# A change to a kernel

A Trainium2 kernel in raw Bass. Each change is traced through the code before it is run; then its result is given, and at the end why.

## The inputs

From the reference program:

~~~python
kernel_name = 'mk_gnn_preln_d2_gnn_r8_59b4fa'
~~~

The reference program's inputs, by name, type and shape:

~~~text
x: float32 [6250, 128]
src: int32 [106250]
dst: int32 [106250]
edge_type_16: int32 [106250]
L0_gnn_W1: float32 [128, 128]
L0_gnn_b1: float32 [128]
L0_gnn_W2: float32 [128, 128]
L0_gnn_b2: float32 [128]
L1_gnn_edge_emb_W: float32 [16, 32]
L1_gnn_msg_W: float32 [128, 160]
L1_gnn_msg_b: float32 [128]
L1_gnn_upd_W: float32 [128, 128]
L1_gnn_upd_b: float32 [128]
L1_gnn_ln_g: float32 [128]
L1_gnn_ln_b: float32 [128]
~~~

## The kernel

This version passes the check below. Parts that the changes do not touch are left out, as marked.

~~~python
import concourse.bass as bass
from concourse import mybir
from contextlib import ExitStack
from collections import namedtuple
P = 128
C = 8
GE = C * P
GROUPS_STEP = 4
STEPS_MAIN = 13
BLOCK_C = GROUPS_STEP * C
GROUPS = 2 * STEPS_MAIN * GROUPS_STEP
Early = namedtuple("Early", "start v blocks groups first")
def gnn_program(nc, N, x, src, dst, first_dst, etype_cols, etype, W1T, b1, W2T, b2, embT, msgWT, msg_b,
# ... lines 14 to 21 left out
    F = x.shape[1]
    TILES = x.shape[0] // P
# ... lines 24 to 26 left out
    LAYERS = 3
    B = STEPS_MAIN
    NB = (B + 4, B + 4, B)
    OFF = (0, NB[0], NB[0] + NB[1])
    SORTED = max(NB)
    EXTRA = SORTED - B
    FIRST = tuple(n * GROUPS_STEP for n in NB)
    NG = tuple(GROUPS - f for f in FIRST)
    GOFF = (0, NG[0], NG[0] + NG[1])
# ... lines 36 to 42 left out
        at = sum(map(len, UNITS))
        UNITS.append(range(at, at + (7 if len(UNITS) < 4 else 6)))
    U, J = len(UNITS), 7
    assert sum(map(len, UNITS)) == BUCKETS and U % 2 == 0
    assert BLOCK_C == 32 and TILES == 49
    assert N + WIN_G <= COLS and N - 1 + WIN_B <= COLS
# ... lines 49 to 52 left out
    assert WIN_B == DIGIT * DIGIT
# ... lines 54 to 60 left out
        at = sum(map(len, PAIR_UNITS))
        PAIR_UNITS.append(range(at, at + (4 if len(PAIR_UNITS) < 4 else 3)))
    PAIR = 2 * U
    PAIRED = NB[1] // 2 * PAIR
    assert PAIR_UNITS[-1][0] >= TILES - 1 and PAIR_UNITS[-1][-1] - SPILL + 1 >= PAIR_UNITS[-1][0]
    assert len(PAIR_UNITS) == PAIR and sum(map(len, PAIR_UNITS)) == BUCKETS
    NEAR_HALVES = ((0, 4), (4, 3))
    ctx = ExitStack()
    with ctx:
# ... lines 70 to 80 left out
        near_tab = nc.dram_tensor("near_tab", (NB[0], P, BUCKETS, WIN_B), bf16, kind="Internal").ap()
# ... lines 82 to 152 left out
        htab = sb("htab", [P, TILES, K3 * F], bf16)
# ... lines 154 to 213 left out
        earlier = take([P, BC, TP], fp16, 2)
# ... lines 215 to 237 left out
        banks = ctx.enter_context(nc.psum_tensor("banks", [P, 8, 512], fp32))
# ... lines 239 to 253 left out
        y_ps = [banks[:, 2 + k, :].rearrange("p (t f) -> p t f", f=F) for k in range(2)]
# ... lines 255 to 284 left out
        group_added = sem("group_added")
# ... lines 286 to 335 left out
        y_made = sem("y_made")
        y_read = sem("y_read")
# ... lines 338 to 342 left out
        first_part = sem("first_part")
        rest_made = sem("rest_made")
        second_part = sem("second_part")
# ... lines 346 to 370 left out
        NV = len(UNITS_POST)
# ... lines 372 to 396 left out
        class Count:
            def __init__(self, eng, layer, b, first):
                self.K = b + OFF[layer]
# ... lines 400 to 402 left out
            def unit(self, u, last_step=False, since=0):
                return self(U, u + 1 - (U if last_step else 0) - OFF[since] * U)
            def before(self, times=1):
                return self(times, 0)
        def tiles_of(v):
            i, h = UNITS_POST[v]
            return range(i * STEP + HALVES[h][0], i * STEP + sum(HALVES[h]))
        def in_unit(v):
            return slice(tiles_of(v)[0], tiles_of(v)[-1] + 1)
# ... lines 412 to 416 left out
        part = lambda k: slice(k * F, (k + 1) * F)
        GROUP_HOT = (0, 2, 4, 6)
        def place(layer, k):
            return (k + 1) * NB[layer] * U // NG[layer] - 1
        PLACES = [[place(layer, k) for k in range(NG[layer])] for layer in range(LAYERS)]
        def group_at(layer, at):
            return PLACES[layer].index(at) if at in PLACES[layer] else None
        class Group:
            def __init__(self, layer, k):
                self.k, self.n, self.g = k, GOFF[layer] + k, FIRST[layer] + k
# ... lines 427 to 434 left out
        def added_with(b):
            return min(2 * (b // 2 + 1), NB[1])
        def early_units(layer):
            half = node_of(FIRST[layer])
            ready = []
            for v in range(NV):
                begin, end = tiles_of(v)[0] * P, (tiles_of(v)[-1] + 1) * P + MARGIN
                if end <= half:
                    blocks = [b for b in range(NB[layer]) if node_of(b * GROUPS_STEP) >= end]
                    ready += [((added_with(b - 1) if layer == 1 else b) * U + 1, v, b, 0) for b in blocks[:1]]
                elif begin >= half + MARGIN:
                    groups = [k for k in range(NG[layer]) if node_of(FIRST[layer] + k) >= end]
                    ready += [(PLACES[layer][k - 1] + 2, v, 0, k) for k in groups[:1]]
            units = []
            for start, v, b, k in sorted(ready):
                if layer == 1:
                    start, first = max([start] + [e.start + APART for e in units[-1:]]), None
                    if start + later(12) >= NB[layer] * U:
                        continue
                else:
                    free = max([0] + [e.first + 2 for e in units[-1:]])
                    first = [at >= start for at in PLACES[layer][free:]].index(True) + free
                    if first + 1 >= NG[layer]:
                        continue
                    start = PLACES[layer][first + 1]
                    if start + 6 >= NB[layer] * U:
                        continue
                units.append(Early(start, v, b, k, first))
            return units
        EARLY = (None, early_units(1), early_units(2))
# ... lines 465 to 470 stand in the diff
            for i, e in enumerate(EARLY[2]):
                if k - e.first in (0, 1):
                    return i, k - e.first
            return None
        def halves_before(k):
            return sum(2 if k > e.first + 1 else 1 if k > e.first else 0 for e in EARLY[2])
        def half_tiles(i, half):
            t = tiles_of(EARLY[2][i].v)
            return t[0:2] if half == 0 else t[2:]
        def at_least(layer):
            low = [0] * GROUPS
            for e in EARLY[layer]:
                end = (tiles_of(e.v)[-1] + 1) * P
                for b in range(NB[layer]):
                    if e.groups == 0 and b >= e.blocks:
                        low[b * GROUPS_STEP] = max(low[b * GROUPS_STEP], end)
                for k in range(NG[layer]):
                    if k >= e.groups:
                        low[FIRST[layer] + k] = max(low[FIRST[layer] + k], end)
            return low
# ... lines 491 to 499 left out
        r_of = lambda i: r_e[i % 2] if i < NE[1] else r_t[i - NE[1]]
        o_of = lambda i: o_e[i % 2] if i < NE[1] else o_t[i - NE[1]]
        LAST = tuple(n * U for n in NB)
# ... lines 503 to 507 left out
        def near_stores(k):
            return 16 * len(range(k, NB[0] * U, NEAR_SLOTS))
        AGAIN = (0, 21, 12)
        AGAIN_AT = (0, 0, AGAIN[1] * NE[1])
        ADD_AT = [min([k for k in range(NG[2]) if PLACES[2][k] >= e.start + 9] + [NG[2] - 1]) for e in EARLY[2]]
        LOAD_AT = [max(PLACES[2][e.first] - 4, EARLY[2][i - 3].start + 13 if i >= 3 else 0) for i, e in enumerate(EARLY[2])]
        assert all(at <= PLACES[2][e.first] for at, e in zip(LOAD_AT, EARLY[2]))
        @block.sync
        def _(sp):
# ... lines 517 to 541 left out
            def store_first(i):
                for h in range(2):
                    sp.wait_ge(parts_ready[h], i + 1)
                    sp.dma_start(tab_v[0][:, tiles(i, h), :], htab[:, tiles(i, h), :]).then_inc(stored[h], 16)
            def store_tables(layer):
                for v in range(NV):
                    h = UNITS_POST[v][1]
                    sp.wait_ge(parts_ready[h], layer * STEPS + v // 2 + 1)
                    sp.dma_start(tab_v[layer][:, in_unit(v), :], htab[:, in_unit(v), :]).then_inc(stored[h], 16)
            def store_h2(i):
                v = ORDER[1][i]
# ... lines 553 to 557 left out
                sp.dma_start(h2_tab[:, in_unit(v), :], rows_[:, 0:len(tiles_of(v)), :]).then_inc(h2_stored[i % 2], 16)
            def store_y(i):
                v = ORDER[1][i]
                sp.wait_ge(y_read, i + 1)
                sp.dma_start(tab_v[2][:, in_unit(v), :], o_of(i)[:, 0:len(tiles_of(v)), :]).then_inc(y_stored[i % 2], 16)
            def store_parts(i):
                v = ORDER[1][i]
                sp.wait_ge(third_part, i + 1)
                sp.dma_start(parts_tab[:, in_unit(v), :], parts_e[i % 2][:, 0:len(tiles_of(v)), :]).then_inc(parts_stored[i % 2], 16)
# ... lines 567 to 573 left out
            def load_h2(i):
                v = ORDER[2][i]
                if i >= 3:
                    sp.wait_ge(out_stored[i % 3], 16 * (i // 3))
                sp.dma_start(z_e[i % 3][:, 0:len(tiles_of(v)), :], h2_tab[:, in_unit(v), :]).then_inc(h2_loaded[i % 3], 16)
            def store_out(i):
                v = ORDER[2][i]
                sp.wait_ge(out_ready, i + 1)
                sp.dma_start(out_v[:, in_unit(v), :], z_e[i % 3][:, 0:len(tiles_of(v)), :]).then_inc(out_stored[i % 3], 16)
# ... lines 583 to 600 left out
            def load_near(n):
                if n >= NB[1] * U:
                    return
                if n >= RING:
                    sp.wait_ge(unit_summed, OFF[1] * U + n - RING + 1)
# ... lines 606 to 613 left out
            for layer in range(LAYERS):
# ... lines 615 to 638 left out
                unrolled(NB[layer], step)
# ... lines 640 to 655 left out
                if layer == 1:
                    for at in range(LAST[1], LAST[1] + later(16) + 1):
                        early_stores(at)
                    sp.wait_ge(far_known, 1)
                    with sp.If(sp.value_load(flag[0:1, 0:1], min_val=0, max_val=P) > 0):
# ... lines 661 to 665 left out
                        for i, e in enumerate(EARLY[1]):
# ... lines 667 to 669 left out
                            sp.dma_start(xres[:, in_unit(e.v), :], x_v[:, in_unit(e.v), :]).then_inc(again_in, 16)
                            sp.wait_ge(again, AGAIN[1] * (i + 1))
                            sp.dma_start(h2_tab[:, in_unit(e.v), :], h2_e[0][:, 0:n, :]).then_inc(again_stored, 16)
                            sp.dma_start(tab_v[2][:, in_unit(e.v), :], o_e[0][:, 0:n, :]).then_inc(again_stored, 16)
                            sp.dma_start(parts_tab[:, in_unit(e.v), :], parts_e[0][:, 0:n, :]).then_inc(again_stored, 16)
# ... lines 675 to 677 left out
                    sp.wait_ge(unit_summed, U * (OFF[1] + NB[1]))
                    sp.wait_ge(sums_ready, 2)
                    for e in EARLY[1]:
                        sp.dma_start(htab[:, in_unit(e.v), :], parts_tab[:, in_unit(e.v), :]).then_inc(parts_loaded, 16)
# ... lines 682 to 688 left out
            for at in range(LAST[2], LAST[2] + 13):
# ... lines 690 to 692 left out
            with sp.If(sp.value_load(flag[0:1, 0:1], min_val=0, max_val=P) > 0):
                sp.wait_ge(block_added, OFF[2] + NB[2])
# ... lines 695 to 703 left out
                for i, e in enumerate(EARLY[2]):
                    n = len(tiles_of(e.v))
                    sp.dma_start(own[:, 0:n, :], h2_tab[:, in_unit(e.v), :]).then_inc(again_in, 16)
                    sp.wait_ge(again, AGAIN_AT[2] + AGAIN[2] * (i + 1))
                    sp.dma_start(out_v[:, in_unit(e.v), :], own[:, 0:n, :]).then_inc(again_stored, 16)
# ... lines 709 to 717 left out
        def _(pool):
# ... lines 719 to 740 left out
            nc.gpsimd.affine_select(out=digit_mask[:, :, :], in_=digit_mask[:, :, :], compare_op=ALU.not_equal, fill=1.0,
                                    base=0, pattern=[[-1, DIGIT], [0, DIGIT]], channel_multiplier=1).then_inc(consts, 1)
            nc.gpsimd.affine_select(out=ident[:, :], in_=ident[:, :], compare_op=ALU.not_equal, fill=1.0,
                                    base=0, pattern=[[-1, P]], channel_multiplier=1).then_inc(consts, 1)
            nc.gpsimd.affine_select(out=below[:, :], in_=below[:, :], compare_op=ALU.is_gt, fill=0.0,
                                    base=0, pattern=[[1, P]], channel_multiplier=-1).then_inc(consts, 1)
            def second_of_unit(v):
                pool.wait_ge(rest_made, v + 1)
                nc.gpsimd.tensor_copy(htab[:, in_unit(v), part(1)], r_u[v % SLOTS][:, 0:len(tiles_of(v)), :])\
                    .then_inc(second_part, 1)
            def clear_sums(layer):
                for i, v in enumerate(ORDER[1] if layer == 1 else range(NV)):
                    own = tiles_of(v)
                    if layer == 0 and i >= 3:
                        second_of_unit(i - 3)
                    if layer == 1:
                        pool.wait_ge(sums_ready, 2)
                    pool.wait_ge(products_done, layer * NV + i + 1)
                    nc.gpsimd.memset(agg[:, own[0] * P:(own[-1] + 1) * P], 0.0).then_inc(sums_cleared, 1)
                nc.gpsimd.memset(agg[:, TILES * P:], 0.0).then_inc(sums_cleared, 1)
# ... lines 761 to 766 stand in the diff
                        pool.wait_ge(y_stored[k], 16 * len(range(k, NV, 2)))
                    return
                for h in range(2):
                    pool.wait_ge(stored[h], 16 * STEPS * (layer + 1))
            def gather(layer, to, cols, done):
                for c in range(C):
                    nc.gpsimd.indirect_dma_start(
                        out=to[:, c, :], out_offset=None, in_=tab[layer],
                        in_offset=bass.IndirectOffsetOnAxis(ap=cols[:, c:c + 1], axis=0)).then_inc(done, 16)
            for k, values in enumerate((LOW, HIGH)):
                for own, value in runs(values):
                    last = nc.gpsimd.memset(limits[:, k, own], float(value))
            last.then_inc(limits_made, 1)
            for i in range(STEPS):
                for h in range(2):
                    pool.wait_ge(rest_h[h], i + 1)
                    nc.gpsimd.tensor_copy(htab[:, tiles(i, h), part(1)], rslot[h]).then_inc(second_h[h], 1)
                for h in range(2):
                    pool.wait_ge(second_h[h], i + 1)
                    nc.gpsimd.tensor_tensor(htab[:, tiles(i, h), part(2)], rslot[h], htab[:, tiles(i, h), part(1)], ALU.subtract)\
                        .then_inc(parts_ready[h], 1)
            def add_rows(z, v):
                n = len(tiles_of(v))
                return nc.gpsimd.tensor_tensor(z[:, 0:n, :], z[:, 0:n, :], xres[:, in_unit(v), :], ALU.add)
            def last_sum(i):
                pool.wait_ge(z_scaled, i + 1)
                pool.wait_ge(x_biased, NV)
                add_rows(z_e[i % 3], ORDER[2][i]).then_inc(out_ready, 1)
            for layer in range(LAYERS):
                to = rows_f if layer == 2 else rows
                for k in range(NG[layer]):
# ... lines 798 to 834 left out
        def _(act):
# ... lines 836 to 846 left out
            def first_parts(i, h, layer, what, value):
                what.then_inc(h_ready[h], 1)
                act.wait_ge(h_ready[h], i * 2 + (layer * 2 * STEPS + 1))
                nc.scalar.activation(htab[:, tiles(i, h), part(0)], value[h], ACT.Copy).then_inc(h_ready[h], 1)
            x_tiles = lambda j, t: xres[:, t, :]
            def make_rows():
                act.wait_ge(code_T_stored, 32 * B)
                for v in range(NV + 1):
                    if v < NV:
                        act.wait_ge(rinv_ready, 1 if v < 2 else 2)
                        act.wait_ge(products_done, v + 1)
                        if v >= SLOTS:
                            act.wait_ge(rest_made, v - SLOTS + 1)
# ... lines 860 to 863 left out
                    if v > 0:
                        act.wait_ge(rows_scaled, v)
                        nc.scalar.activation(htab[:, in_unit(v - 1), part(0)], h_u[(v - 1) % SLOTS][:, 0:len(tiles_of(v - 1)), :],
                                             ACT.Copy).then_inc(first_part, 1)
            def standard_deviation(layer, i):
                own = in_unit(ORDER[layer][i])
                act.wait_ge(stats_known, (layer - 1) * NV + i + 1)
                nc.scalar.activation(std[:, own], var[:, own], ACT.Sqrt, bias=eps[:, 0:1]).then_inc(std_known, 1)
            def relu_rows(i, to):
                for j, t in enumerate(tiles_of(ORDER[1][i])):
# ... lines 874 to 883 left out
            def source_turned(i):
                n = len(tiles_of(ORDER[1][i])) * P
                act.wait_ge(turn_done, i + 1)
                if i >= 2:
                    act.wait_ge(y_made, i - 1)
                ps = early_turn_ps if i < NE[1] else turn_ps[(i - NE[1]) % 2]
                nc.scalar.activation(turned[i % 2][:, 0:n], ps[:, 0:n], ACT.Copy).then_inc(turn_read, 1)
            def source_products(i):
                n = len(tiles_of(ORDER[1][i]))
                act.wait_ge(y_made, i + 1)
                if 2 <= i < NE[1]:
                    act.wait_ge(y_stored[i % 2], 16 * (i // 2))
                    act.wait_ge(rest_made, NV + i - 1)
                ps = early_y_ps if i < NE[1] else y_ps[(i - NE[1]) % 2]
                nc.scalar.activation(o_of(i)[:, 0:n, :], ps[:, 0:n, :], ACT.Copy).then_inc(y_read, 1)
            def parts_of(i):
                v = ORDER[1][i]
                return parts_e[i % 2][:, 0:len(tiles_of(v)), :] if i < NE[1] else htab[:, in_unit(v), :]
            def source_first(i):
                n = len(tiles_of(ORDER[1][i]))
                act.wait_ge(y_read, i + 1)
                if 2 <= i < NE[1]:
                    act.wait_ge(parts_stored[i % 2], 16 * (i // 2))
                nc.scalar.activation(parts_of(i)[:, :, part(0)], o_of(i)[:, 0:n, :], ACT.Copy).then_inc(first_part, 1)
            def source_second(i):
                n = len(tiles_of(ORDER[1][i]))
                act.wait_ge(rest_made, NV + i + 1)
                nc.scalar.activation(parts_of(i)[:, :, part(1)], r_of(i)[:, 0:n, :], ACT.Copy).then_inc(second_part, 1)
            def early_sources(at):
                for i, e in enumerate(EARLY[1]):
# ... lines 914 to 919 left out
                    if at == e.start + later(9):
                        source_products(i)
                        source_first(i)
                    if at == e.start + later(11):
                        source_second(i)
            def sources_again():
                for i, e in enumerate(EARLY[1]):
                    n = len(tiles_of(e.v))
                    first = AGAIN[1] * i
                    own = in_unit(e.v)
                    act.wait_ge(again, first + 7)
                    nc.scalar.activation(std[:, own], var[:, own], ACT.Sqrt, bias=eps[:, 0:1]).then_inc(again, 1)
                    act.wait_ge(again, first + 10)
                    relu_rows(i, h_e[0]).then_inc(again, 1)
                    act.wait_ge(again, first + 14)
                    nc.scalar.activation(turned[0][:, 0:n * P], early_turn_ps[:, 0:n * P], ACT.Copy).then_inc(again, 1)
                    act.wait_ge(again, first + 16)
                    nc.scalar.activation(o_e[0][:, 0:n, :], early_y_ps[:, 0:n, :], ACT.Copy).then_inc(again, 1)
                    act.wait_ge(again, first + 17)
                    nc.scalar.activation(parts_e[0][:, 0:n, part(0)], o_e[0][:, 0:n, :], ACT.Copy).then_inc(again, 1)
# ... lines 940 to 946 stand in the diff
                        source_rows(s - 1)
                    if NE[1] <= s - 2 < NV:
# ... lines 949 to 957 stand in the diff
                                                scale=rstd[2][:, t:t + 1])
                return last
            def last_rows(i):
                act.wait_ge(norm_known, NV + i + 1)
                unit_rows(i, z_e[i % 3]).then_inc(normalised, 1)
            def early_last(at):
                for i, e in enumerate(EARLY[2]):
                    if at == e.start + 3:
                        standard_deviation(2, i)
                    if at == e.start + 5:
                        last_rows(i)
            def last_again():
                for i, e in enumerate(EARLY[2]):
                    first = AGAIN_AT[2] + AGAIN[2] * i
                    own = in_unit(e.v)
                    act.wait_ge(again, first + 6)
                    nc.scalar.activation(std[:, own], var[:, own], ACT.Sqrt, bias=eps[:, 0:1]).then_inc(again, 1)
                    act.wait_ge(again, first + 9)
                    unit_rows(i, z_again).then_inc(again, 1)
            def tail_last():
# ... lines 978 to 1010 left out
            for layer in range(LAYERS):
# ... lines 1012 to 1031 left out
                unrolled(NB[layer], step)
# ... lines 1033 to 1050 left out
        def _(pe):
            def mm(to, left, right, start=True, stop=True):
                return nc.tensor.matmul(to, left, right, start=start, stop=stop)
            def window_sum(layer, s):
                to = sum_ps[s if layer else 0]
                for c in range(C):
# ... lines 1057 to 1059 left out
                    for k in range(K3):
                        last = mm(to, rows[s][:, c, part(k)], hot_b[s][:, c, :],
# ... lines 1062 to 1111 left out
            def near_sum(to, from_, first, u, buckets):
                for j in buckets:
                    t = UNITS[u][j]
                    for k in range(K3):
                        last = mm(to, htab[:, row_tile(first, t), part(k)], from_[:, j, :],
# ... lines 1117 to 1127 left out
            def pick(c, u, j):
# ... lines 1129 to 1132 left out
                for k in range(K3):
                    mm(to, left, htab[:, tile, part(k)], k == 0, False)
# ... lines 1135 to 1138 left out
            def unit_products(layer, i, ps):
                for j, t in enumerate(tiles_of(ORDER[layer][i])):
                    last = mm(ps[:, j, :], agg[:, nodes_of(t)], (None, w2, wu)[layer][:, :])
                return last
            def unit_turns(i, ps, rows_):
                for j, _ in enumerate(tiles_of(ORDER[1][i])):
                    last = nc.tensor.transpose(ps[:, j * P:(j + 1) * P], rows_[:, j, :], ident[:, :])
                return last
            def unit_y(i, ps, turned_):
                for j, _ in enumerate(tiles_of(ORDER[1][i])):
                    last = mm(ps[:, j, :], turned_[:, j * P:(j + 1) * P], wm[:, :])
                return last
            def early_products(at):
                for i, e in enumerate(EARLY[1]):
                    if at == e.start:
                        if e.blocks:
                            pe.wait_ge(block_added, OFF[1] + e.blocks)
                        if e.groups:
                            pe.wait_ge(group_added, GOFF[1] + e.groups)
# ... lines 1158 to 1160 left out
                    if at == e.start + later(5):
                        pe.wait_ge(normalised, i + 1)
                        if i > 0:
                            pe.wait_ge(y_read, i)
                        unit_turns(i, early_turn_ps, h_e[i % 2]).then_inc(turn_done, 1)
                    if at == e.start + later(7):
                        pe.wait_ge(turn_read, i + 1)
                        unit_y(i, early_y_ps, turned[i % 2]).then_inc(y_made, 1)
# ... lines 1169 to 1175 left out
            for layer in range(LAYERS):
# ... lines 1177 to 1194 left out
                def near_unit(n, before, now):
                    for h in range(2):
                        if n < NB[0] * U:
# ... lines 1198 to 1200 left out
                def loaded_unit(n, firsts):
                    pair, s = divmod(n, PAIR)
                    pe.wait_ge(near_loaded[ring_slot(n)], 16 * (n // RING + 1))
                    if s == 0 and pair >= 2:
                        pe.wait_ge(block_added, OFF[1] + 2 * (pair - 1))
# ... lines 1206 to 1208 left out
                    else:
                        own = PAIR_UNITS[s]
                        for t in range(own[0], min(own[-1] + 1, TILES)):
                            for k in range(K3):
                                last = mm(to, htab[:, t, part(k)], from_[:, :, t - own[0], :],
                                          (t, k) == (0, 0), (t, k) == (TILES - 1, K3 - 1))
                        spilled = range(TILES, BUCKETS) if s == PAIR - 1 else ()
                        for b, first in enumerate(firsts):
                            for t in spilled:
                                for k in range(K3):
                                    last = mm(spill_ps[pair % 2][:, b, :], htab[:, row_tile(first, t), part(k)],
# ... lines 1220 to 1222 left out
                def step(b, first):
                    nonlocal before
                    c = Count(pe, layer, b, first)
                    if layer != 1 or b % 2 == 0:
                        firsts[:] = [pe.value_load(first_tile[0:1, bass.ds(k * GROUPS_STEP, 1)], min_val=0,
                                                   max_val=TILES - SPILL)
                                     for k in ((b, b + 1) if layer == 1 and b + 1 < NB[1] else (b,))]
                    c.first_tile = firsts[0]
                    for u in range(U):
                        k = group_at(layer, b * U + u)
# ... lines 1233 to 1255 left out
                        if k is None:
# ... lines 1257 to 1259 left out
                        if this.n > 0:
                            pe.wait_ge(group_added, this.n)
# ... lines 1262 to 1272 left out
                        if layer == 2 and unit_at(k) is not None:
                            i, half = unit_at(k)
                            if EARLY[2][i].blocks:
                                pe.wait_ge(block_added, OFF[2] + EARLY[2][i].blocks)
# ... lines 1277 to 1282 left out
                    if layer == 0 and b == NB[0] - 1:
                        near_unit(NB[0] * U, before, before)
# ... lines 1285 to 1296 left out
                unrolled(NB[layer], step)
# ... lines 1298 to 1324 left out
                                unit_turns(i, early_turn_ps, h_e[0]).then_inc(again, 1)
                                pe.wait_ge(again, first + 15)
                                unit_y(i, early_y_ps, turned[0]).then_inc(again, 1)
                weight = (w1, w2, wu)[layer]
                pe.wait_ge(sums_ready, layer + 1)
                if layer == 2:
                    for i in range(NE[2], NV):
                        unit_products(2, i, post_ps[i - NE[2]]).then_inc(products_done, 1)
                    continue
                if layer == 1:
                    for i in range(NE[1], NV):
                        unit_products(1, i, post_ps[i - NE[1]]).then_inc(products_done, 1)
                    for s in range(NE[1], NV + 1):
                        if s < NV:
                            pe.wait_ge(normalised, s + 1)
                            j = s - NE[1]
                            if j >= 2:
                                pe.wait_ge(turn_read, s - 1)
                            unit_turns(s, turn_ps[j % 2], h_of(s)).then_inc(turn_done, 1)
                        if s > NE[1]:
# ... lines 1345 to 1350 stand in the diff
                    last = mm(degree_ps[:, t:t + 1], cnt[:, nodes_of(t)], ident[:, 0:1])
                last.then_inc(degree_done, 1)
                for v in range(NV):
                    if v >= 4:
                        pe.wait_ge(rows_scaled, v - 3)
                    for j, t in enumerate(tiles_of(v)):
                        mm(post_ps[v % 4][:, j, :], agg[:, nodes_of(t)], weight[:, :], True, False)
                        last = mm(post_ps[v % 4][:, j, :], cnt[:, nodes_of(t)], b1_row[:, :], False, True)
                    last.then_inc(products_done, 1)
                    if v == 1:
                        pe.wait_ge(count_rows_in, 16)
                        pe.wait_ge(rinv_ready, 1)
                        mm(degree_ps[:, SOON:], count_rows[:, :], ident[0:TILES, SOON:TILES]).then_inc(degree_done, 1)
        @block.vector
        def _(dve):
            steps = Steps(dve)
            V = nc.vector
            def chained(*instructions):
                for make in instructions:
                    steps.done(make())
# ... lines 1371 to 1396 left out
            def rests(i, layer, value, first=False):
                for h in range(2):
# ... lines 1399 to 1401 left out
                    V.tensor_tensor(rslot[h], value[h], htab[:, tiles(i, h), part(0)], ALU.subtract).then_inc(rest_h[h], 1)
# ... lines 1403 to 1549 left out
            def sort_turned(b, n, stored_before):
                dve.wait_ge(code_T_done, n)
                if stored_before is not None:
# ... lines 1553 to 1641 left out
            def unit_x(i):
                dve.wait_ge(x_in, 16)
                steps.done(add_b2(ORDER[1][i]))
            def unit_stats(i):
                v = ORDER[1][i]
# ... lines 1647 to 1669 left out
            def unit_moments(layer, i):
                own = in_unit(ORDER[layer][i])
                steps.wait()
                steps.done(spread_of(own))
                steps.wait()
                steps.done(squares_of(own))
                steps.wait()
                variance_of(own).then_inc(stats_known, 1)
            def unit_norm(layer, i):
                own = in_unit(ORDER[layer][i])
                dve.wait_ge(std_known, (layer - 1) * NV + i + 1)
                chained(lambda: V.reciprocal(rstd[layer][:, own], std[:, own]))
                shift_of(layer, own).then_inc(norm_known, 1)
            def source_biased(i):
                v = ORDER[1][i]
                n = len(tiles_of(v))
                dve.wait_ge(normalised, i + 1)
                if i >= 2:
                    dve.wait_ge(h2_stored[i % 2], 16 * (i // 2))
                V.tensor_tensor(h2_e[i % 2][:, 0:n, :], h_e[i % 2][:, 0:n, :], all_of(upd_all, v), ALU.add).then_inc(h2_made, 1)
                V.tensor_tensor(xres[:, in_unit(v), :], xres[:, in_unit(v), :], all_of(b_all, v), ALU.add).then_inc(x_biased, 1)
# ... lines 1691 to 1701 stand in the diff
                n = len(tiles_of(ORDER[1][i]))
                dve.wait_ge(second_part, NV + i + 1)
                V.tensor_tensor(parts_of(i)[:, :, part(2)], r_of(i)[:, 0:n, :], parts_of(i)[:, :, part(1)], ALU.subtract)\
                    .then_inc(third_part, 1)
            def early_rows(at):
                for i in range(NE[1], NV):
                    if at == 40 + 8 * (i - NE[1]) + 4:
                        unit_x(i)
                for i, e in enumerate(EARLY[1]):
                    if at == e.start + later(1):
                        unit_x(i)
                    if at == e.start + later(2):
                        unit_stats(i)
                        unit_moments(1, i)
                    if at == e.start + later(4):
                        unit_norm(1, i)
                    if at == e.start + later(7):
                        source_biased(i)
                    if at == e.start + later(10):
                        source_rest(i)
                    if at == e.start + later(12):
                        source_third(i)
            def rows_again():
                for i, e in enumerate(EARLY[1]):
                    n, own = len(tiles_of(e.v)), in_unit(e.v)
# ... lines 1727 to 1752 left out
                    V.tensor_tensor(r_e[0][:, 0:n, :], o_e[0][:, 0:n, :], parts_e[0][:, 0:n, part(0)], ALU.subtract).then_inc(again, 1)
                    dve.wait_ge(again, first + 20)
                    V.tensor_tensor(parts_e[0][:, 0:n, part(2)], r_e[0][:, 0:n, :], parts_e[0][:, 0:n, part(1)], ALU.subtract)\
                        .then_inc(again, 1)
            def last_stats(i):
                dve.wait_ge(z2_made, 2 * min(i + 1, NE[2]) + max(0, i + 1 - NE[2]))
                for j, t in enumerate(tiles_of(ORDER[2][i])):
                    last = V.bn_stats(stats[:, t, :], z_e[i % 3][:, j, :])
                steps.done(last)
            def row_biased(j):
                v = TAIL[1][j]
                V.tensor_tensor(xres[:, in_unit(v), :], xres[:, in_unit(v), :], all_of(b_all, v), ALU.add).then_inc(x_biased, 1)
            def loaded_rows(i):
                v = ORDER[2][i]
# ... lines 1767 to 1770 left out
            def last_scaled(i):
                v = ORDER[2][i]
# ... lines 1773 to 1788 left out
            def last_again():
                for i, e in enumerate(EARLY[2]):
                    n, own, z = len(tiles_of(e.v)), in_unit(e.v), z_again
# ... lines 1792 to 1818 left out
            def far_edges(piece):
# ... lines 1820 to 1822 left out
                now = (NB[0] - B) * BC
# ... lines 1824 to 1881 left out
            now = (NB[0] - B) * BC
            far_n = None
            for layer in range(LAYERS):
                def window_add(at, size, ps, cps, groups, blocks, added, counted, spill=None):
                    base = dve.value_load(base_all[0:1, bass.ds(at, 1)], min_val=0, max_val=N)
                    window = bass.ds(base, size)
                    if groups:
                        dve.wait_ge(group_added, groups)
                    if blocks:
                        dve.wait_ge(block_added, blocks)
                    if spill is not None:
# ... lines 1893 to 1900 left out
                def group_add(k, blocks):
                    this = Group(layer, k)
                    dve.wait_ge(summed[this.ring], this.done)
                    slot = this.slot if layer else 0
                    window_add(this.g, WIN_G, sum_ps[slot], cnt_ps[slot], this.n, blocks, group_added, group_counted)
                    if layer == 2 and unit_at(k) is not None:
                        i, half = unit_at(k)
                        if half == 0:
                            loaded_rows(i)
                        for j, t in enumerate(half_tiles(i, half)):
                            last = add_sum(z_e[i % 3][:, 2 * half + j, :], spare_ps[j], t)
                        last.then_inc(z2_made, 1)
                def block_add(b, groups):
                    blocks = OFF[layer] + b
                    dve.wait_ge(unit_summed, (OFF[1] + added_with(b) if layer == 1 else blocks + 1) * U)
                    if layer == 0:
                        dve.wait_ge(block_counted, blocks + 1)
                        if b + 1 < B:
                            dve.wait_ge(code_T_done, b + 2)
                    ps = pair_ps[b // 2 % 2][:, b % 2, :] if layer == 1 else bsum_ps[layer][b % 2]
                    spill = spill_ps[b // 2 % 2][:, b % 2, :] if layer == 1 and b * U < PAIRED else None
                    window_add(b * GROUPS_STEP, WIN_B, ps, bcnt_ps, groups, blocks, block_added, block_counted_in, spill)
                def groups_before(at):
                    return GOFF[layer] + sum(place <= at - behind for place in PLACES[layer])
                behind = 2 if layer == 0 else 1
                cleared_at = 2 if layer == 0 else 2 + layer * (2 * STEPS + 1)
                def main(b, first):
# ... lines 1928 to 1965 left out
                    def sort_step(u):
# ... lines 1967 to 1982 left out
                        elif u == 3 and b + 1 < NB[0]:
# ... lines 1984 to 1999 left out
                        if b == NB[0] - 1 and u >= 3:
# ... lines 2001 to 2003 left out
                    for u in range(U):
                        at = b * U + u
                        hot_next, done = group_at(layer, at + 1), group_at(layer, at - behind)
                        add_at = (2, 0, 0)[layer]
                        if layer == 0 and at + 1 < NB[0] * U:
# ... lines 2009 to 2011 left out
                        if hot_next is not None:
# ... lines 2013 to 2015 left out
                        if layer == 1:
                            blocks = OFF[1] + (b // 2 * 2 if at > b // 2 * PAIR else max(b // 2 * 2 - 2, 0))
                        else:
                            blocks = OFF[layer] + (b if u > add_at else max(b - 1, 0))
                        if layer == 2 and u > 0 and u in GROUP_HOT:
                            group_rows(GROUP_HOT.index(u))
                        if done is not None:
                            if done == 0:
                                dve.wait_ge(sums_cleared, cleared_at)
                            group_add(done, blocks)
                        if layer == 1:
                            if at % PAIR == 0 and not first:
                                for k in (b - 2, b - 1):
                                    block_add(k, groups_before(at))
                        elif u == add_at and not first:
                            block_add(b - 1, groups_before(at))
                        if layer == 0:
                            sort_step(u)
                        if layer == 2 and u == 0:
                            group_rows(0)
                        if layer == 1:
                            if at in (16, 17):
                                types_of_rows(at - 16)
                            early_rows(at)
                        elif layer == 2:
# ... lines 2041 to 2050 stand in the diff
                dve.wait_ge(block_added, OFF[layer] + NB[layer])
                dve.wait_ge(block_counted_in, NB[0])
                if layer == 0:
                    dve.wait_ge(far_known, 1)
                    far_n = dve.value_load(flag[0:1, 0:1], min_val=0, max_val=P)
                with dve.If(far_n > 0):
                    ADDS = 3 * WINDOWS + 1
                    if layer == 0:
                        V.memset(cnt, 0.0).then_inc(counts_cleared, 1)
                        dve.wait_ge(counts_cleared, 1)
                    if layer == 2:
                        V.tensor_copy(far[:, extra], far_group[:, :]).then_inc(far_swapped, 1)
                        dve.wait_ge(far_swapped, 1)
                    def fb_group(g, first):
                        V.tensor_copy(fb_idx_cols[:, :], src_all[:, bass.ds(g * C, C)]).then_inc(fb_idx, 1)
                        if layer == 2:
                            dve.wait_ge(fb_types_in, g * 16 + 16)
                            make_types_hot(0).then_inc(fb_types_hot, 1)
                        dve.wait_ge(fb_gathered, g * (16 * C) + 16 * C * (layer * GROUPS + 1))
                        if layer == 2:
# ... lines 2071 to 2078 left out
                            if layer == 0:
                                make_hot(layer, 1, all_w)
                            make_hot(layer, 0, far_w[:, :]).then_inc(fb_hot, 1)
                            dve.wait_ge(fb_hot, at)
                            if layer == 0:
                                V.tensor_single_scalar(all_w, all_w, float(-P), op=ALU.add)
                            V.tensor_single_scalar(far_w[:, :], far_w[:, :], float(-P), op=ALU.add).then_inc(fb_added, 1)
                            dve.wait_ge(fb_summed, at)
                            window = bass.ds(w * P, P)
                            V.tensor_tensor(agg[:, window], agg[:, window], sum_ps[0], ALU.add).then_inc(fb_added, 1)
                            if layer == 0:
                                V.tensor_tensor(cnt[:, window], cnt[:, window], cnt_ps[0], ALU.add).then_inc(fb_added, 1)
                            else:
                                dve.engine_nop().then_inc(fb_added, 1)
                        loop(dve, WINDOWS, fb_window)
                    loop(dve, GROUPS, fb_group)
                    dve.wait_ge(fb_added, (layer + 1) * ADDS * GROUPS)
                    if layer == 1:
                        rows_again()
                        dve.wait_ge(again_stored, 48 * NE[1])
# ... lines 2099 to 2104 stand in the diff
                        dve.wait_ge(degree_done, k + 1)
                        steps.done(V.tensor_single_scalar(has[:, own], degree_ps[:, own], 1.0, op=ALU.min))
                        chained(lambda: V.tensor_single_scalar(rinv[:, own], degree_ps[:, own], 1.0, op=ALU.max))
                        V.reciprocal(rinv[:, own], rinv[:, own]).then_inc(rinv_ready, 1)
                def unit_rest(v):
                    n = len(tiles_of(v))
                    dve.wait_ge(first_part, v + 1)
                    if v >= SLOTS:
                        dve.wait_ge(parts_ready[UNITS_POST[v - SLOTS][1]], STEPS + (v - SLOTS) // 2 + 1)
                    V.tensor_tensor(r_u[v % SLOTS][:, 0:n, :], h_u[v % SLOTS][:, 0:n, :], htab[:, in_unit(v), part(0)],
                                    ALU.subtract).then_inc(rest_made, 1)
                def unit_third(v):
                    dve.wait_ge(second_part, v + 1)
                    V.tensor_tensor(htab[:, in_unit(v), part(2)], r_u[v % SLOTS][:, 0:len(tiles_of(v)), :],
                                    htab[:, in_unit(v), part(1)], ALU.subtract).then_inc(parts_ready[UNITS_POST[v][1]], 1)
                if layer == 0:
                    for k in range(NEAR_SLOTS):
                        dve.wait_ge(near_stored[k], near_stores(k))
                    for s in range(NV + 1):
                        if s < NV:
                            unit_rest(s)
                        if s > 0:
                            unit_third(s - 1)
                    continue
                if layer == 1:
                    for s in range(NE[1], NV + 1):
                        if s < NV:
                            unit_stats(s)
                            unit_moments(1, s)
                        if s > NE[1]:
# ... lines 2135 to 2140 stand in the diff
                    dve.wait_ge(third_part, NV)
                    for k in range(2):
                        dve.wait_ge(y_stored[k], 16 * len(range(k, NV, 2)))
                    continue
                for s in range(NE[2], NV + 3):
                    if s < NV:
                        i = s
                        loaded_rows(i)
                        dve.wait_ge(products_done, 2 * NV + i - NE[2] + 1)
                        for j, t in enumerate(tiles_of(ORDER[2][i])):
                            last = add_sum(z_e[i % 3][:, j, :], post_ps[i - NE[2]][:, j, :], t)
                        last.then_inc(z2_made, 1)
                        last_stats(i)
                        unit_moments(2, i)
                    if NE[2] <= s - 1 < NV:
                        unit_norm(2, s - 1)
                    if NE[2] <= s - 2 < NV:
                        last_scaled(s - 2)
def kernel(**inputs):
    import numpy as np
# ... lines 2161 to 2164 left out
    N, F = a["x"].shape
    E = a["src"].shape[0]
    assert (GROUPS - 1) * GE < E <= GROUPS * GE
# ... lines 2168 to 2197 left out
~~~

## The check

Each version is built for the chip and then run in the instruction-level simulator with its race detector on. The run must end, and the outputs must be finite and agree with the reference within bounds. A version can fail by a data race, a semaphore race, a deadlock, NaN or inf, wrong values, a read of memory that it has not written, or a refusal by the build. The simulator fills memory that was never written with NaN and refuses most reads of bytes that still belong to an earlier tile.

## Change 1, to the kernel above

~~~diff
--- before.py
+++ after.py
@@ -465,6 +465,7 @@
         NE = (0, len(EARLY[1]), len(EARLY[2]))
         TAIL = [None] + [[v for v in range(NV) if v not in [e.v for e in EARLY[layer]]] for layer in (1, 2)]
         ORDER = [None] + [[e.v for e in EARLY[layer]] + TAIL[layer] for layer in (1, 2)]
+        assert PLACES[1][-1] == NB[1] * U - 1 and PLACES[1][-2] < NB[1] * U - 1 and (GOFF[1] + NG[1] - 1) % 2 == 1
         assert len(TAIL[1]) <= 4 and len(TAIL[2]) <= 3
         z_again = z_e[(NE[2] + 2) % 3]
         def unit_at(k):
@@ -761,6 +762,14 @@
                 if layer == 0:
                     for v in range(NV - 3, NV):
                         second_of_unit(v)
+                else:
+                    for i in range(NE[1], NV):
+                        second_of_tail(i)
+            def second_of_tail(i):
+                own = in_unit(ORDER[1][i])
+                pool.wait_ge(rest_made, NV + i + 1)
+                nc.gpsimd.tensor_copy(htab[:, own, part(1)], r_of(i)[:, 0:len(tiles_of(ORDER[1][i])), :])\
+                    .then_inc(second_part, 1)
             def table_complete(layer):
                 if layer == 2:
                     for k in range(2):
@@ -940,7 +949,7 @@
                     act.wait_ge(again, first + 19)
                     nc.scalar.activation(parts_e[0][:, 0:n, part(1)], r_e[0][:, 0:n, :], ACT.Copy).then_inc(again, 1)
             def tail_sources():
-                for s in range(NE[1], NV + 5):
+                for s in range(NE[1], NV + 3):
                     if s < NV:
                         standard_deviation(1, s)
                     if NE[1] <= s - 1 < NV:
@@ -949,9 +958,6 @@
                         source_turned(s - 2)
                     if NE[1] <= s - 3 < NV:
                         source_products(s - 3)
-                        source_first(s - 3)
-                    if NE[1] <= s - 4 < NV:
-                        source_second(s - 4)
             def unit_rows(i, z):
                 for j, t in enumerate(tiles_of(ORDER[2][i])):
                     last = nc.scalar.activation(z[:, j, :], z[:, j, :], ACT.Identity, bias=nmr[2][:, t:t + 1],
@@ -1345,6 +1351,8 @@
                             i = s - 1
                             pe.wait_ge(turn_read, i + 1)
                             pe.wait_ge(y_read, i - 1)
+                            if i - 2 >= NE[1]:
+                                pe.wait_ge(first_part, NV + i - 1)
                             unit_y(i, y_ps[(i - NE[1]) % 2], turned[i % 2]).then_inc(y_made, 1)
                     continue
                 for t in range(SOON):
@@ -1691,11 +1699,17 @@
             def parts_of(i):
                 v = ORDER[1][i]
                 return parts_e[i % 2][:, 0:len(tiles_of(v)), :] if i < NE[1] else htab[:, in_unit(v), :]
+            def source_first(i):
+                dve.wait_ge(y_made, i + 1)
+                V.tensor_copy(parts_of(i)[:, :, part(0)], y_ps[(i - NE[1]) % 2][:, 0:len(tiles_of(ORDER[1][i])), :])\
+                    .then_inc(first_part, 1)
             def source_rest(i):
                 n = len(tiles_of(ORDER[1][i]))
                 dve.wait_ge(first_part, NV + i + 1)
                 if i < NE[1]:
                     dve.wait_ge(h2_made, i + 1)
+                else:
+                    dve.wait_ge(y_read, i + 1)
                 V.tensor_tensor(r_of(i)[:, 0:n, :], o_of(i)[:, 0:n, :], parts_of(i)[:, :, part(0)], ALU.subtract)\
                     .then_inc(rest_made, 1)
             def source_third(i):
@@ -2041,10 +2055,14 @@
                             early_last(at)
                 owns = []
                 unrolled(NB[layer], main)
-                for at in range(LAST[layer] - behind, LAST[layer]):
-                    if group_at(layer, at) is not None:
-                        group_add(group_at(layer, at), OFF[layer] + NB[layer] - 1)
-                block_add(NB[layer] - 1, groups_before(LAST[layer]))
+                if layer == 1:
+                    block_add(NB[1] - 1, GOFF[1] + NG[1] - 1)
+                    dve.wait_ge(group_added, GOFF[1] + NG[1] - 1)
+                else:
+                    for at in range(LAST[layer] - behind, LAST[layer]):
+                        if group_at(layer, at) is not None:
+                            group_add(group_at(layer, at), OFF[layer] + NB[layer] - 1)
+                    block_add(NB[layer] - 1, groups_before(LAST[layer]))
                 if layer == 0:
                     dve.wait_ge(setup_done, 1)
                     V.tensor_copy(flag[0:1, 0:1], flag_ps).then_inc(far_known, 1)
@@ -2099,6 +2117,9 @@
                     elif layer == 2:
                         last_again()
                         dve.wait_ge(again_stored, 48 * NE[1] + 16 * NE[2])
+                if layer == 1:
+                    group_add(NG[1] - 1, OFF[1] + NB[1])
+                    dve.wait_ge(group_added, GOFF[1] + NG[1])
                 dve.engine_nop().then_inc(sums_ready, 1)
                 if layer == 0:
                     for k, own in enumerate((slice(0, SOON), slice(SOON, TILES))):
@@ -2135,6 +2156,7 @@
                             unit_norm(1, s - 1)
                     for s in range(NE[1], NV + 1):
                         if s < NV:
+                            source_first(s)
                             source_rest(s)
                         if s > NE[1]:
                             source_third(s - 1)
~~~

### Trace

1. The hunks in order.
   - Hunk 1: an assert on `PLACES[1]` and on the parity of the last layer-1 group.
   - Hunk 2: Pool gets `second_of_tail`, called at the end of `clear_sums(1)`. It reads `r_of(i)`, writes `htab` part 1 and increments `second_part`.
   - Hunks 3 and 4: ACT `tail_sources` loses `source_first` and `source_second`; its range ends at `NV + 3`.
   - Hunk 5: PE waits on `first_part` before reusing a `y_ps` bank.
   - Hunk 6: DVE gets `source_first`, reading `y_ps` (banks 2 and 3); the tail `source_rest` waits on `y_read`.
   - Hunks 7 and 8: layer 1's last `group_add` moves behind the far-edge block.
   - Hunk 9: DVE calls `source_first(s)` before `source_rest(s)`.

2. Does the moved group keep its one add? NB = (17, 17, 13). `place(1, k)` for k = NG-1 is NB*U - 1, so the first assert term holds. In layer 1 `behind` is 1. The loop's last trip has at = LAST-1 and looks for a group placed at LAST-2. The old tail loop covered only at = LAST-1, the last group. The new code adds that group once, by `group_add(NG[1] - 1, OFF[1] + NB[1])`. No group is lost or doubled.

3. Do the counts around it work? `block_add(16, GOFF+NG-1)` waits for the groups already added, and blocks 14 and 15 went in at at = 16*U, a multiple of PAIR. Then `group_added >= GOFF+NG-1` and the existing `block_added >= OFF+17` hold. The final add waits for both, increments to GOFF+NG, and DVE waits for that before `sums_ready`. Layer 2's first `this.n` is GOFF[2] = GOFF[1] + NG[1] by the printed tuple for layer 2 (NG[0] + NG[1]), so PE's wait there is met. No `early_products` wait can need the last group, since `e.groups` comes from `range(NG[layer])` and is at most NG-1.

4. Could the far block overwrite the pending sum? The fallback's DVE reads `sum_ps[0]`. The new assert makes the last index odd, and `window_sum` uses `sum_ps[s if layer else 0]`. The formula for `this.slot` is left out, but the assert fits slot 1. The fallback adds to `agg` are finished by `fb_added` before the last add. PE's unit products wait for `sums_ready >= 2`, so no later PE phase reuses that bank early. The fallback's left-out waits cannot be judged.

5. `first_part` now has two incrementing engines. ACT gives NV in layer 0 and then NE[1] early units; DVE gives the tail. Could a DVE increment stand in for an ACT one? DVE's early `source_rest(i)` waited for `first_part >= NV+i+1` through i = NE-1, ahead of any tail `source_first`. The increments are ordered. PE's wait NV+i-1 for i = NE+2 gives NV+NE+1, exactly unit NE's read. That frees bank 2 for unit NE+2, and `y_read >= i-1` covers ACT's read of the same unit.

6. `second_part`: ACT early, then Pool tail. Pool's unit i waits for `rest_made >= NV+i+1`. DVE issues the tail rests after the early `source_third` calls, which waited for ACT's increments. A Pool increment therefore cannot precede an early one, and source_third(i)'s NV+i+1 means unit i's own copy.

7. Deadlock: take NE..NE+3 as the tail. DVE's first loop needs every standard deviation. ACT reaches `standard_deviation(1, NE+3)` after `source_turned(NE)` at step NE+2, which needs only PE's turn of NE. So DVE can finish its norms without any `source_first`. PE blocks first at unit_y(NE+2), on DVE's unit NE; that needs y_made NE+1, already issued. DVE's source_rest(NE) waits for ACT's products(NE), at ACT step NE+3 after source_turned(NE+1), and that turn needs PE's turn of NE+1 and y_made >= NE only. No cycle there.

8. Pool's side of the same question: `second_of_tail` follows memsets waiting for `sums_ready` and all `products_done`. PE issues every tail product ahead of the turns. So Pool reaches the copies, and DVE's source_third(NE), after source_rest(NE+1), gets its increment. The call site of `clear_sums(1)` is left out; it already waited for `sums_ready` 2, so the gathers of layer 1 are behind it or independent of the new copies.

9. ACT's shortened loop: s runs to NV+2, and s-3 = NV-1, so the last product copy remains. The removed `source_first` carried a wait on `y_read` and `source_second` one on `rest_made`. The new rest waits for `y_read` itself before reading `o_of(i)`, and Pool waits for `rest_made` before reading `r_of(i)`. `r_t` has a tile per tail unit, so no reuse arises.

10. `htab` ownership: DVE and Pool write tail rows that layer 1's near sums read. `y_made` is incremented by PE after those sums, and the Trainium skill's PSUM page states matmuls complete in program order. Pool's copy is behind that through `first_part` and `rest_made`. DVE's own read of part 0 waits for the completed `first_part`. Operands: DVE reads fp32 PSUM and writes bf16 SBUF, and Pool touches only SBUF, so both are legal. The rounding to bf16 acts on the same fp32 value that `o_of` holds, so the three-part split is unchanged.

11. Do ACT and DVE meet in a `y_ps` bank? `source_products(i)` and `source_first(i)` both start at `y_made >= i+1`, and no line orders the two. On silicon the skill's PSUM page says two engines reading one bank and quadrant at once collide, read against read included. In memory terms these are two reads, with no written byte, and PE's next write waits for both. Whether the check's detector counts overlapping reads is not shown; this stays open as a hazard.

12. Weighing: the counts, the deferred sum, the two shared semaphores and the tail pipeline all close. The riskiest new access is DVE's read of `y_ps` beside ACT's; against PE's rewrite it is closed by `pe.wait_ge(first_part, NV + i - 1)`. What remains is the read-read bank overlap, a possible B if the detector treats it as a conflict. A race in the ordinary sense is absent, so a pass is the likelier result.

Verdict before the run: it passes the check (chance of passing: 69 in 100).

### Result

The version failed with a data race.

~~~text
PsumBankConflict: PSUM bank conflict (core 0): Activation READ(banks) and the earlier DVE READ(banks) both use PSUM bank 2, partitions 0-31, and nothing orders them: the earlier instruction is DVE instruction #1600 and engine Activation is only synchronized with DVE instructions through #1597.
Prior Instruction I-31147 : DVE TensorCopy wait:S[y_made]>=11 out=[dt.bfloat16@htab_set+9600:[[18816, 128], [384, 3], [1, 128]]] in=[dt.float32@banks_set+1024:[[4096, 128], [1, 384]]]  update:S[first_part]++1
Current Instruction I-6439 : ACT Activation wait:S[y_made]>=11 out=[dt.float32@region_a_set+4096:[[6300, 128], [1, 384]]] in=[dt.float32@banks_set+1024:[[4096, 128], [1, 384]], 0, 1, 0] func=ActivationFunctionType.Copy  update:S[y_read]++1
~~~

## Trying a fix

Step 11 found it. DVE #1600 is `source_first`, and the ACT `Activation` is `source_products`. Both wait only for `y_made >= 11`, then read bank 2 unordered; ACT is synchronized through DVE #1597. DVE must also wait for ACT's `y_read`, which `source_rest` needs anyway.

~~~diff
--- before.py
+++ after.py
@@ -1702,4 +1702,5 @@
             def source_first(i):
                 dve.wait_ge(y_made, i + 1)
+                dve.wait_ge(y_read, i + 1)
                 V.tensor_copy(parts_of(i)[:, :, part(0)], y_ps[(i - NE[1]) % 2][:, 0:len(tiles_of(ORDER[1][i])), :])\
                     .then_inc(first_part, 1)
~~~

ACT's read of unit i now completes before DVE's, in both `y_ps` banks, and PE still waits for `first_part` before rewriting. Of PE, ACT's `source_products(i)` needs only turns and products issued before `unit_y(i + 2)`, and DVE finishes its norms before any tail `source_first`, so no cycle appears. No count changes. The remaining risk is a later fault in layer 2 that the first one hid, such as left-out reuse of `r_t`, `htab` or banks 2 and 3. Chance of passing: 87 in 100.

The patched version passed the check.

The run confirms that the bank conflict is gone and that no fault showed behind it in this check; the patched version was not run on a chip. The patch cures the fault. It gives up the overlap of the two reads, and the wait on `y_made` in DVE's `source_first` and the `else` wait on `y_read` in `source_rest` become redundant. "DVE must also wait" is too strong: ACT could instead wait for `first_part` in the tail's `source_products`.

## Why change 1 failed

The deciding rule is that of the Trainium skill's PSUM page: no two engines may access one bank and quadrant at once, reads against reads included. A common wait on PE's `y_made` starts both readers and orders neither against the other. Before the change ACT's own `source_first` read `o_of(i)`, the copy in SBUF, so in the printed lines ACT alone read the tail's sums through `y_ps`.

A chip would be exposed too: the page measures `PSUM_COLLISION`, status 1004 and mostly wrong read data when such reads overlap. This kernel on a chip: not run.

The trace in hindsight. Step 11 found the exact pair and cited the page's rule on reads, then left it open because the detector's treatment of overlapping reads "is not shown". The page calls this a hardware error, so the pair deserved more weight than a chance of 69. Step 12 set it aside with "A race in the ordinary sense is absent", as if only a written byte made a conflict. Its statement that `pe.wait_ge(first_part, NV + i - 1)` closes the new read against PE's rewrite holds, but that line does nothing between DVE's and ACT's reads of the same unit.

Before the run, the two equal waits, `act.wait_ge(y_made, i + 1)` and `dve.wait_ge(y_made, i + 1)`, over the same `y_ps` index showed the conflict.

Step 10's remark that DVE may read fp32 PSUM holds but concerns legality only.

To carry over. When a change gives an engine a new access to a PSUM bank, as by moving a read from an SBUF copy to the bank it came from, check that the new reader is ordered against every other engine's access to that bank and quadrant, reads included; a shared wait on the producer does not do this.
